# A change to a kernel

A Trainium2 kernel in raw Bass. Each change is traced through the code before it is run; then its result is given, and at the end why.

## The inputs

From the reference program:

~~~python
kernel_name = 'mk_sandwich_d2_jaxref_r8_a6d8a6'
~~~

The reference program's inputs, by name, type and shape:

~~~text
L0_attn_x: float32 [2, 512, 512]
L0_attn_wq: float32 [512, 512]
L0_attn_wk: float32 [512, 512]
L0_attn_wv: float32 [512, 512]
L0_attn_wo: float32 [512, 512]
L0_ffn_gate_w: float32 [1376, 512]
L0_ffn_up_w: float32 [1376, 512]
L0_ffn_down_w: float32 [512, 1376]
L0_ffn_gate_a: float32 [16, 512]
L0_ffn_gate_b: float32 [1376, 16]
L0_ffn_up_a: float32 [16, 512]
L0_ffn_up_b: float32 [1376, 16]
L0_ffn_down_a: float32 [16, 1376]
L0_ffn_down_b: float32 [512, 16]
L1_attn_Win: float32 [64, 512]
L1_attn_bin: float32 [64]
L1_attn_ln1_w: float32 [4, 64]
L1_attn_ln1_b: float32 [4, 64]
L1_attn_phz_re: float32 [4, 64]
L1_attn_phz_im: float32 [4, 64]
L1_attn_lc_re: float32 [4, 64]
L1_attn_lc_im: float32 [4, 64]
L1_attn_sc_lin: float32 [4, 64]
L1_attn_ln2_w: float32 [4, 64]
L1_attn_ln2_b: float32 [4, 64]
L1_attn_W1: float32 [4, 256, 64]
L1_attn_b1: float32 [4, 256]
L1_attn_W2: float32 [4, 64, 256]
L1_attn_b2: float32 [4, 64]
L1_attn_lnl_w: float32 [64]
L1_attn_lnl_b: float32 [64]
L1_attn_Wout: float32 [512, 64]
L1_attn_bout: float32 [512]
L1_ffn_w1: int32 [5504, 64]
L1_ffn_s1: float32 [11008]
L1_ffn_w2: int32 [5504, 64]
L1_ffn_s2: float32 [11008]
L1_ffn_w3: int32 [5504, 64]
L1_ffn_s3: float32 [11008]
~~~

## The kernel

This version passes the check below. Parts that the changes do not touch are left out, as marked.

~~~python
from contextlib import ExitStack
import concourse.bass as bass
from concourse import mybir
F32 = mybir.dt.float32
F32R = mybir.dt.float32r
BF16 = mybir.dt.bfloat16
I32 = mybir.dt.int32
ALU = mybir.AluOpType
ACT = mybir.ActivationFunctionType
AX_X = mybir.AxisListType.X
P = 128
B, S, D = 2, 512, 512
N = B * S
NT = N // P
TB = S // P
KD = D // P
H, HD = 32, 16
NPAIR = H // 2
F = 1376
HT = [(k * P, min(P, F - k * P)) for k in range((F + P - 1) // P)]
GROUPS = [(0, 6), (6, 11)]
RING = 7
RANK = 16
GROUP4 = 64
C = 64
DEPTH, DFF = 4, 256
EPS = 1e-5
def sandwich(nc, a, out):
    es = ExitStack()
    sems = {}
    def sem(name):
        if name not in sems:
            sems[name] = es.enter_context(nc.semaphore(name))
        return sems[name]
    def sb(ctx, name, shape, dt=F32):
        return ctx.enter_context(nc.sbuf_tensor(name, shape, dt))
    with es:
        bank = [es.enter_context(nc.psum_tensor(f"bank{i}", [P, 512], F32)) for i in range(8)]
        x = sb(es, "x", [P, NT, D])
        xt_hi = sb(es, "xt_hi", [P, KD, N], F32R)
        xt_lo = sb(es, "xt_lo", [P, KD, N], F32R)
        y = sb(es, "y", [P, NT, D])
        ident = sb(es, "ident", [P, P])
        ident16 = sb(es, "ident16", [P, P], BF16)
        causal16 = sb(es, "causal16", [P, P], BF16)
# ... lines 46 to 52 left out
        at = ExitStack()
        with at:
            w_hi = sb(at, "w_hi", [P, 3, KD, D], F32R)
            w_lo = sb(at, "w_lo", [P, 3, KD, D], F32R)
            qk = sb(at, "qk", [P, 2, NT, D])
            v = sb(at, "v", [P, NT, D])
            rope_c = sb(at, "rope_c", [P, 2, TB, HD])
            rope_s = sb(at, "rope_s", [P, 2, TB, HD])
            negmax = sb(at, "negmax", [P, B * H * TB])
            esum = sb(at, "esum", [P, B * H * TB])
            einv = sb(at, "einv", [P, B * H * TB])
            with ExitStack() as sub:
                w_raw = sb(sub, "w_raw", [P, KD, D])
                rot_c = sb(sub, "rot_c", [P, 2, D])
                rot_s = sb(sub, "rot_s", [P, 2, D])
            with ExitStack() as sub:
                spread = sb(sub, "spread", [P, 4, 4, P], F32R)
                stack = sb(sub, "stack", [P, 2, 2, D], F32R)
                probs = sb(sub, "probs", [P, 3, D])
                probs_t = sb(sub, "probs_t", [P, 2, D])
                o_hi = sb(sub, "o_hi", [P, 2, KD, P], F32R)
                o_lo = sb(sub, "o_lo", [P, 2, KD, P], F32R)
        with ExitStack() as ff:
# ... lines 76 to 114 left out
            wk = sb(mx, "wk", [P, 10, S])
            g1 = sb(mx, "g1", [P, 4, S])
        block = es.enter_context(nc.Block())
        UNITS = [(b, h, i) for b in range(B) for h in range(H) for i in range(TB)]
        PAIRS = [(b, p) for b in range(B) for p in range(NPAIR)]
        UP = 2 * TB
        COMBOS = ((0, 0), (0, 1), (1, 0))
        XT_LAG = 4
        XT = (xt_hi, xt_lo)
        def hid(m):
            return HT[m][1]
        @block.sync
        def _(sp):
            for t in range(NT):
                sp.dma_start(x[:, t, :], a["x"][t * P:(t + 1) * P, :]).then_inc(sem(f"x_in{t}"), 16)
                if t == 0:
                    sp.dma_start(ident[:, :], a["ident"]).then_inc(sem("consts_in"), 16)
                    sp.dma_start(neghalf[:, :], a["neghalf"]).then_inc(sem("consts_in"), 16)
                    sp.dma_start(rope_c[:, :, :, :], a["rope_c"]).then_inc(sem("consts_in"), 16)
                    sp.dma_start(rope_s[:, :, :, :], a["rope_s"]).then_inc(sem("consts_in"), 16)
                    sp.dma_start(ident16[:, :], a["ident16"]).then_inc(sem("consts_in"), 16)
                    sp.dma_start(causal16[:, :], a["causal16"]).then_inc(sem("consts_in"), 16)
            for j, name in enumerate(("wq", "wk", "wv", "wo")):
                if j:
                    sp.wait_ge(sem("w_split"), j)
                sp.dma_start(w_raw[:, :, :], a[name].rearrange("(k p) n -> p k n", p=P)).then_inc(sem("w_in"), 16)
            sp.wait_ge(sem("w_split"), 4)
            sp.dma_start(w_raw[:, :, :], a["spread"]).then_inc(sem("w_in"), 16)
            def ffn_loads(s):
                sp.wait_ge(sem(f"xt_ready{s}"), NT)
                if s == 1:
                    for r, (na, nb) in enumerate((("gate_bt", "gate_a"), ("up_bt", "up_a"), ("down_a", "down_bt"))):
                        sp.dma_start(lora_a[32 * r:32 * r + RANK, :], a[na]).then_inc(sem("side_in1"), 16)
                        sp.dma_start(lora_b[32 * r:32 * r + RANK, :], a[nb]).then_inc(sem("side_in1"), 16)
                    wgu, wd, raw_gu, raw_d = a["gu_t"], a["down_t"], wgu_raw[:, :, :, :], wd_raw[:, :, :]
                else:
                    for c in range(2):
                        sp.dma_start(s4[32 * c:32 * c + 8, :], a["s13"][c]).then_inc(sem("side_in3"), 16)
                        sp.dma_start(s4sel[32 * c:32 * c + 8, :, :], a["s4sel"]).then_inc(sem("side_in3"), 16)
                        sp.dma_start(s4d[64 * c:64 * c + 43, :], a["s2"]).then_inc(sem("side_in3"), 16)
                        sp.dma_start(s4dsel[64 * c:64 * c + 43, :], a["s4dsel"][c]).then_inc(sem("side_in3"), 16)
                    sp.dma_start(shifts[:, :, :], a["shifts"]).then_inc(sem("side_in3"), 16)
                    wgu, wd = a["w13"], a["w2"]
                    raw_gu, raw_d = wgu_raw[:, :, :, :].bitcast(I32), wd_raw[:, :, :].bitcast(I32)
# ... lines 159 to 178 left out
        def _(pool):
            pool_steps = [0]
            def link(ins):
                pool_steps[0] += 1
                ins.then_inc(sem("pool_step"), 1)
                pool.wait_ge(sem("pool_step"), pool_steps[0])
            def inv_std(n, t, stats, done):
                pool.wait_ge(sem(stats), t + 1)
                link(nc.gpsimd.tensor_scalar(ve[:, n, t:t + 1], mv[:, n, t, 1:2], EPS, None, ALU.add))
                nc.gpsimd.tensor_tensor(rstd[:, n, t:t + 1], ve[:, n, t:t + 1], neghalf[:, 0:1], ALU.pow).then_inc(sem(done), 1)
            def norm_out(s):
                for t in range(NT + 2):
                    if t < NT:
                        inv_std(2 * s + 1, t, f"y_stats{s}", f"y_rstd{s}")
                    if 1 <= t <= NT:
                        u = t - 1
                        pool.wait_ge(sem(f"y_norm{s}"), u + 1)
                        nc.gpsimd.tensor_tensor(x[:, u, :], x[:, u, :], y[:, u, :], ALU.add).then_inc(sem(f"x_sum{s}"), 1)
                    if t >= 2 and s < 3:
                        inv_std(2 * s + 2, t - 2, f"x_stats{s + 1}", f"x_rstd{s + 1}")
            nc.gpsimd.memset(epst[:, :], EPS).then_inc(sem("eps_set"), 1)
            pool.wait_ge(sem("consts_in"), 6 * 16)
            for t in range(NT):
                inv_std(0, t, "x_stats0", "x_rstd0")
            for t in range(NT):
                for j in range(2):
                    u = 2 * t + j
                    pool.wait_ge(sem("rotated"), u + 1)
                    nc.gpsimd.tensor_tensor(qk[:, j, t, :], rot_c[:, j, :], rot_s[:, j, :], ALU.add).then_inc(sem("qk_ready"), 1)
            norm_out(0)
            def ffn(s):
                for v_ in range(len(HT) + 1):
                    if v_ < len(HT):
                        m, n = v_, hid(v_)
                        for g in range(2):
                            pool.wait_ge(sem(f"whi{s}"), 3 * m + g + 1)
                            if m >= 2:
                                pool.wait_ge(sem(f"gu{s}"), 2 * (m - 1))
                            r = 2 * (m % 2) + g
                            nc.gpsimd.tensor_tensor(wgu_lo[:, r, :, 0:n], wgu_raw[:, r, :, 0:n],
                                                    wgu_hi[:, r, :, 0:n].bitcast(F32), ALU.subtract).then_inc(sem(f"wlo{s}"), 1)
                        pool.wait_ge(sem(f"whi{s}"), 3 * m + 3)
                        if m >= RING:
# ... lines 222 to 238 left out
            for l in range(DEPTH):
                pool.wait_ge(sem("mix_silu"), l + 1)
                nc.gpsimd.tensor_tensor(wk[:, 4, :], wk[:, 2, :], sn[:, l, :], ALU.mult).then_inc(sem("sin_mod"), 1)
                pool.wait_ge(sem("sin_scan"), l + 1)
                nc.gpsimd.tensor_tensor(wk[:, 8, :], wk[:, 6, :], sn[:, l, :], ALU.mult).then_inc(sem("sin_demod"), 1)
            norm_out(2)
            ffn(3)
            norm_out(3)
        @block.scalar
        def _(act):
            def xt_tile(s, t):
                if 0 <= t < NT:
                    act.wait_ge(sem(f"xt_psum{s}"), t + 1)
                    nc.scalar.activation(xt_hi[:, :, t * P:(t + 1) * P], bank[6 + t % 2][:, :].rearrange("p (k n) -> p k n", k=KD),
                                         ACT.Copy).then_inc(sem(f"xt_hi{s}"), 1)
            for t in range(NT):
                xt_tile(0, t)
            for j in range(3):
                act.wait_ge(sem("w_in"), 16 * (j + 1))
                nc.scalar.activation(w_hi[:, j, :, :], w_raw[:, :, :], ACT.Copy).then_inc(sem("w_split_hi"), 1)
            for t in range(NT):
                act.wait_ge(sem("proj"), 3 * t + 3)
                nc.scalar.activation(v[:, t, :], bank[(3 * t + 2) % 6][:, :], ACT.Copy).then_inc(sem("v_ready"), 1)
            act.wait_ge(sem("w_in"), 64)
            act.wait_ge(sem("proj"), 3 * NT)
            nc.scalar.activation(w_hi[:, 0, :, :], w_raw[:, :, :], ACT.Copy).then_inc(sem("w_split_hi"), 1)
            act.wait_ge(sem("w_in"), 80)
            act.wait_ge(sem("qk_ready"), 2 * NT)
            nc.scalar.activation(spread[:, :, :, :], w_raw[:, :, :].rearrange("p a (b c) -> p a b c", b=4), ACT.Copy).then_inc(sem("spread_ready"), 1)
            act.wait_ge(sem("spread_ready"), 1)
            def block_hi(n):
                for j in range(2):
                    act.wait_ge(sem("block_psum"), 2 * n + j + 1)
                    nc.scalar.activation(w_hi[:, 1 + n % 2, j, :], bank[6 + j][:, :], ACT.Copy).then_inc(sem("block_hi"), 1)
            def stack_q(g):
                act.wait_ge(sem("stack_psum"), 2 * g + 1)
                nc.scalar.activation(stack[:, g % 2, 0, :], bank[6][:, :], ACT.Copy).then_inc(sem("stack_q"), 1)
            def evac(u):
                i = UNITS[u][2]
                act.wait_ge(sem("pt_psum"), u + 1)
                if u >= 2:
                    act.wait_ge(sem("pv"), u - 1)
                nc.scalar.activation(probs_t[:, u % 2, 0:(i + 1) * P], bank[2 + u % 2][:, 0:(i + 1) * P],
                                     ACT.Copy).then_inc(sem("pt_act"), 1)
            block_hi(0)
            stack_q(0)
            for u, (b, h, i) in enumerate(UNITS):
                g = u // UP
                if u % UP == 1 and (g + 1) % 4 == 0 and g + 1 < len(PAIRS):
                    block_hi((g + 1) // 4)
                if u % UP == 4 and g + 1 < len(PAIRS):
                    stack_q(g + 1)
                act.wait_ge(sem("row_max"), u + 1)
                if u >= 3:
                    act.wait_ge(sem("pt_psum"), u - 2)
                nc.scalar.activation(probs[:, u % 3, 0:(i + 1) * P], bank[u % 2][:, 0:(i + 1) * P], ACT.Exp,
                                     bias=negmax[:, u:u + 1], accum_out=esum[:, u:u + 1]).then_inc(sem("exp"), 1)
                if u >= 1 and (u - 1) % 2 == 1:
                    evac(u - 1)
            evac(len(UNITS) - 1)
            for t in range(NT + XT_LAG + 1):
                if t < NT:
                    act.wait_ge(sem("o_psum"), t + 1)
                    if t >= 2:
                        act.wait_ge(sem("wo_done"), t - 1)
                    nc.scalar.activation(o_hi[:, t % 2, :, :], bank[4 + t % 2][:, :].rearrange("p (k n) -> p k n", k=KD),
                                         ACT.Copy).then_inc(sem("o_hi"), 1)
                if 1 <= t <= NT:
                    act.wait_ge(sem("wo_done"), t)
                    nc.scalar.activation(y[:, t - 1, :], bank[(t - 1) % 2][:, :], ACT.Copy).then_inc(sem("y_ready0"), 1)
                xt_tile(1, t - 1 - XT_LAG)
            def ffn(s):
                def w_high(m):
                    n = hid(m)
                    for g in range(2):
                        r = 2 * (m % 2) + g
                        act.wait_ge(sem(f"wfull{s}"), 3 * m + g + 1)
                        if m >= 2:
                            act.wait_ge(sem(f"gu{s}"), 2 * (m - 1))
                        nc.scalar.activation(wgu_hi[:, r, :, 0:n], wgu_raw[:, r, :, 0:n], ACT.Copy).then_inc(sem(f"whi{s}"), 1)
                def wd_high(m):
                    n = hid(m)
                    act.wait_ge(sem(f"wfull{s}"), 3 * m + 3)
                    if m >= RING:
                        act.wait_ge(sem(f"down{s}"), NT)
                    nc.scalar.activation(wd_hi[0:n, m % RING, :], wd_raw[0:n, m % 2, :], ACT.Copy).then_inc(sem(f"whi{s}"), 1)
# ... lines 325 to 337 left out
                def partial():
                    for t in range(NT):
                        act.wait_ge(sem(f"down{s}"), t + 1)
                        nc.scalar.activation(y[:, t, :], bank[4 + t % 2][:, :], ACT.Copy).then_inc(sem(f"y_part{s}"), 1)
# ... lines 342 to 360 left out
            def mix_norm(n):
                act.wait_ge(sem("centred"), n + 1)
                nc.scalar.activation(wk[:, 0, :], bank[0][:, :], ACT.Square).then_inc(sem("mix_sq"), 1)
                act.wait_ge(sem("mix_var"), n + 1)
                nc.scalar.activation(wk[:, 1, :], bank[1][:, :], ACT.Ln, bias=epst[:, 0:1]).then_inc(sem("mix_ln"), 1)
                act.wait_ge(sem("mix_ln"), n + 1)
                nc.scalar.activation(wk[:, 9, :], wk[:, 1, :], ACT.Exp, scale=-0.5).then_inc(sem("mix_rstd"), 1)
# ... lines 368 to 383 left out
        def _(dve):
            dve_steps = [0]
            def link(ins):
                dve_steps[0] += 1
                ins.then_inc(sem("dve_step"), 1)
                dve.wait_ge(sem("dve_step"), dve_steps[0])
            def stats(n, t, src, done):
                link(nc.vector.bn_stats(bnst[:, :], src))
                nc.vector.bn_aggr(mv[:, n, t, :], bnst[:, :]).then_inc(sem(done), 1)
                dve.wait_ge(sem(done), t + 1)
            def norm_x(s, t):
                dve.wait_ge(sem(f"x_rstd{s}"), t + 1)
                if t >= 2:
                    dve.wait_ge(sem(f"xt_psum{s}"), t - 1)
                nc.vector.tensor_scalar(xn[:, t % 2, :], x[:, t, :], mv[:, 2 * s, t, 0:1], rstd[:, 2 * s, t:t + 1],
                                        ALU.subtract, ALU.mult).then_inc(sem(f"xn{s}"), 1)
            def low_xt(s, t):
                dve.wait_ge(sem(f"xt_hi{s}"), t + 1)
                nc.vector.tensor_tensor(xt_lo[:, :, t * P:(t + 1) * P], bank[6 + t % 2][:, :].rearrange("p (k n) -> p k n", k=KD),
                                        xt_hi[:, :, t * P:(t + 1) * P].bitcast(F32), ALU.subtract).then_inc(sem(f"xt_ready{s}"), 1)
# ... lines 404 to 422 left out
            for t in range(NT + 2):
# ... lines 424 to 428 left out
                if t >= 2:
                    low_xt(0, t - 2)
            def w_low(j, dst):
                dve.wait_ge(sem("w_split_hi"), j + 1)
                nc.vector.tensor_tensor(w_lo[:, dst, :, :], w_raw[:, :, :], w_hi[:, dst, :, :].bitcast(F32),
                                        ALU.subtract).then_inc(sem("w_split"), 1)
            dve.wait_ge(sem("consts_in"), 6 * 16)
            for j in range(3):
                w_low(j, j)
            for t in range(NT):
# ... lines 439 to 453 left out
            w_low(3, 0)
            dve.wait_ge(sem("w_split"), 4)
            dve.wait_ge(sem("spread_ready"), 1)
            def block_lo(n):
                for j in range(2):
                    dve.wait_ge(sem("block_hi"), 2 * n + j + 1)
                    nc.vector.tensor_tensor(w_lo[:, 1 + n % 2, j, :], bank[6 + j][:, :], w_hi[:, 1 + n % 2, j, :].bitcast(F32),
                                            ALU.subtract).then_inc(sem("block_split"), 1)
            def stack_k(g):
                dve.wait_ge(sem("stack_psum"), 2 * g + 2)
                nc.vector.tensor_copy(stack[:, g % 2, 1, :], bank[7][:, :]).then_inc(sem("stack_k"), 1)
            def evac(u):
                i = UNITS[u][2]
                dve.wait_ge(sem("pt_psum"), u + 1)
                if u >= 2:
                    dve.wait_ge(sem("pv"), u - 1)
                nc.vector.tensor_copy(probs_t[:, u % 2, 0:(i + 1) * P], bank[2 + u % 2][:, 0:(i + 1) * P]).then_inc(sem("pt_dve"), 1)
            def finish_pair(g):
                b, p = PAIRS[g]
                dve.wait_ge(sem("exp"), UP * (g + 1))
                dve.wait_ge(sem("pv"), UP * (g + 1))
                link(nc.vector.reciprocal(einv[:, UP * g:UP * g + UP], esum[:, UP * g:UP * g + UP]))
                src = bank[4 + g % 2][:, 0:UP * HD].rearrange("p (h i d) -> p i h d", h=2, i=TB)
                inv = einv[:, UP * g:UP * g + UP].rearrange("p (h i) -> p i h", h=2).unsqueeze(3).to_broadcast([P, TB, 2, HD])
                dst = y[:, TB * b:TB * b + TB, 2 * HD * p:2 * HD * p + 2 * HD].rearrange("p i (h d) -> p i h d", h=2)
                nc.vector.tensor_tensor(dst, src, inv, ALU.mult).then_inc(sem("o_ready"), 1)
            block_lo(0)
            stack_k(0)
            for u, (b, h, i) in enumerate(UNITS):
                g = u // UP
                if u % UP == 1 and (g + 1) % 4 == 0 and g + 1 < len(PAIRS):
                    block_lo((g + 1) // 4)
                if u % UP == 4 and g + 1 < len(PAIRS):
                    stack_k(g + 1)
                dve.wait_ge(sem("scores"), u + 1)
                nc.vector.tensor_reduce(negmax[:, u:u + 1], bank[u % 2][:, 0:(i + 1) * P], AX_X, ALU.max,
                                        negate=True).then_inc(sem("row_max"), 1)
                if u >= 1 and (u - 1) % 2 == 0:
                    evac(u - 1)
                if u % UP == 3 and u // UP:
                    finish_pair(u // UP - 1)
            finish_pair(len(PAIRS) - 1)
            def turned_low(t):
                dve.wait_ge(sem("o_hi"), t + 1)
                nc.vector.tensor_tensor(o_lo[:, t % 2, :, :], bank[4 + t % 2][:, :].rearrange("p (k n) -> p k n", k=KD),
                                        o_hi[:, t % 2, :, :].bitcast(F32), ALU.subtract).then_inc(sem("o_split"), 1)
            norm_out(0, turned_low)
            def ffn(s):
# ... lines 502 to 530 left out
                def hidden(m):
                    n = hid(m)
                    for hf_ in range(2):
                        u = 2 * m + hf_
                        dve.wait_ge(sem(f"silu{s}"), u + 1)
                        if u >= 2:
                            dve.wait_ge(sem(f"h_lo{s}"), u - 1)
                        nc.vector.tensor_tensor(hf[0:n, u % 2, :], sg[0:n, u % 2, :], bank[2 * (u % 2) + 1][0:n, :],
                                                ALU.mult).then_inc(sem(f"h_full{s}"), 1)
# ... lines 540 to 548 left out
                def make_y(t):
                    dve.wait_ge(sem(f"down{s}"), NT + t + 1)
                    dve.wait_ge(sem(f"y_part{s}"), t + 1)
                    nc.vector.tensor_tensor(y[:, t, :], y[:, t, :], bank[4 + t % 2][:, :], ALU.add).then_inc(sem(f"y_ready{s}"), 1)
# ... lines 553 to 557 left out
            PR, PI, LR, LI = 2, 3, 4, 5
# ... lines 559 to 568 left out
            def complex_mul(dc, ds, ac, as_, bc, bs, t1, t2):
                link(nc.vector.tensor_tensor(t1, ac, bc, ALU.mult))
                link(nc.vector.tensor_tensor(t2, as_, bs, ALU.mult))
                link(nc.vector.tensor_tensor(dc, t1, t2, ALU.subtract))
                link(nc.vector.tensor_tensor(t1, ac, bs, ALU.mult))
                link(nc.vector.tensor_tensor(t2, as_, bc, ALU.mult))
                link(nc.vector.tensor_tensor(ds, t1, t2, ALU.add))
# ... lines 576 to 595 left out
            def mix_norm(n):
                dve.wait_ge(sem("mix_rstd"), n + 1)
                nc.vector.tensor_tensor(wk[:, 7, :], bank[0][:, :], wk[:, 9, :], ALU.mult).then_inc(sem("mix_norm"), 1)
# ... lines 599 to 623 left out
            def mixer_y(t):
                dve.wait_ge(sem("mix_out"), t + 1)
                nc.vector.tensor_tensor(y[:, t, :], bank[2 + t % 2][:, :], bout[:, :], ALU.add).then_inc(sem("y_ready2"), 1)
# ... lines 627 to 629 left out
        def _(pe):
            def xt_tile(s, t):
                if 0 <= t < NT:
                    pe.wait_ge(sem(f"xn{s}"), t + 1)
                    if t >= 2:
                        pe.wait_ge(sem(f"xt_ready{s}"), t - 1)
                    for k in range(KD):
                        ins = nc.tensor.transpose(bank[6 + t % 2][:, k * P:(k + 1) * P], xn[:, t % 2, k * P:(k + 1) * P], ident[:, :])
                    ins.then_inc(sem(f"xt_psum{s}"), 1)
            def split_product(dst, lhs, rhs, ks, start=True, stop=True):
                todo = [(k, i, j) for k in ks for i, j in COMBOS]
                for n, (k, i, j) in enumerate(todo):
                    ins = nc.tensor.matmul(dst, lhs(i, k), rhs(j, k), start=start and n == 0, stop=stop and n == len(todo) - 1)
                return ins
            pe.wait_ge(sem("consts_in"), 6 * 16)
            for t in range(NT):
                xt_tile(0, t)
            pe.wait_ge(sem("xt_ready0"), NT)
            W = (w_hi, w_lo)
            for t in range(NT):
                for j in range(3):
# ... lines 651 to 653 left out
                    if t >= 2:
                        pe.wait_ge(sem("v_ready" if j == 2 else "rotated"), t - 1 if j == 2 else 2 * (t - 2) + j + 1)
                    split_product(bank[u % 6][:, :], lambda i, k: XT[i][:, k, t * P:(t + 1) * P],
                                  lambda i, k: W[i][:, j, k, :], range(KD)).then_inc(sem("proj"), 1)
            pe.wait_ge(sem("qk_ready"), 2 * NT)
            pe.wait_ge(sem("v_ready"), NT)
            def turn_block(n):
                b, c = divmod(n, KD)
                if n:
                    pe.wait_ge(sem("stack_q"), 4 * n)
                    pe.wait_ge(sem("stack_k"), 4 * n)
                for j in range(2):
                    for i in range(TB):
                        ins = nc.tensor.transpose(bank[6 + j][:, i * P:(i + 1) * P], qk[:, j, TB * b + i, c * P:(c + 1) * P], ident[:, :])
                    ins.then_inc(sem("block_psum"), 1)
            def stacks(g):
                n = g // 4
                for j in range(2):
                    if g % 4 == 0:
                        pe.wait_ge(sem("block_split"), 2 * n + j + 1)
                    else:
                        pe.wait_ge(sem("stack_k" if j else "stack_q"), g)
                    for part in range(2):
                        ins = nc.tensor.matmul(bank[6 + j][:, :], spread[:, 2 * j + part, g % 4, :], W[part][:, 1 + n % 2, j, :],
                                               start=(part == 0), stop=(part == 1))
                    ins.then_inc(sem("stack_psum"), 1)
            def scores(u):
                b, h, i = UNITS[u]
                g = u // UP
                if u % UP == 0:
                    pe.wait_ge(sem("stack_q"), g + 1)
                    pe.wait_ge(sem("stack_k"), g + 1)
                if u >= 2:
                    pe.wait_ge(sem("exp"), u - 1)
                rows = slice(64 * (h % 2), 64 * (h % 2) + 64)
                dst = bank[u % 2]
                nc.tensor.matmul(dst[:, 0:(i + 1) * P], stack[rows, g % 2, 0, i * P:(i + 1) * P],
                                 stack[rows, g % 2, 1, 0:(i + 1) * P], start=True, stop=False)
                nc.tensor.matmul(dst[:, i * P:(i + 1) * P], ident16[:, :], causal16[:, :], start=False, stop=True).then_inc(sem("scores"), 1)
            def turn(u):
                i = UNITS[u][2]
                pe.wait_ge(sem("exp"), u + 1)
                if u >= 2:
                    pe.wait_ge(sem("pt_dve" if u % 2 == 0 else "pt_act"), (u - 2) // 2 + 1)
                for k in range(i + 1):
                    ins = nc.tensor.transpose(bank[2 + u % 2][:, k * P:(k + 1) * P], probs[:, u % 3, k * P:(k + 1) * P], ident[:, :])
                ins.then_inc(sem("pt_psum"), 1)
            def weighted(u):
                b, h, i = UNITS[u]
                g = u // UP
                pe.wait_ge(sem("pt_dve" if u % 2 == 0 else "pt_act"), u // 2 + 1)
                if u % UP == 0 and g >= 2:
                    pe.wait_ge(sem("o_ready"), g - 1)
                col = (u % UP) * HD
                for k in range(i + 1):
                    ins = nc.tensor.matmul(bank[4 + g % 2][:, col:col + HD], probs_t[:, u % 2, k * P:(k + 1) * P],
                                           v[:, TB * b + k, HD * h:HD * h + HD], start=(k == 0), stop=(k == i))
                ins.then_inc(sem("pv"), 1)
            pe.wait_ge(sem("spread_ready"), 1)
            turn_block(0)
            stacks(0)
            scores(0)
            scores(1)
            for u in range(len(UNITS)):
                g = u // UP
                if u % UP == 0 and (g + 1) % 4 == 0 and g + 1 < len(PAIRS):
                    turn_block((g + 1) // 4)
                if u % UP == 3 and g + 1 < len(PAIRS):
                    stacks(g + 1)
                turn(u)
                if u + 2 < len(UNITS):
                    scores(u + 2)
                if u:
                    weighted(u - 1)
            weighted(len(UNITS) - 1)
            pe.wait_ge(sem("o_ready"), len(PAIRS))
            for t in range(NT + XT_LAG + 1):
                if t < NT:
                    if t >= 2:
# ... lines 733 to 816 left out
            def mix_norm(n):
                pe.wait_ge(sem("h_ready"), n + 1)
                nc.tensor.matmul(bank[0][:, :], cmat[:, :], hm[:, :], start=True, stop=True).then_inc(sem("centred"), 1)
                pe.wait_ge(sem("mix_sq"), n + 1)
                nc.tensor.matmul(bank[1][:, :], bmat[:, :], wk[:, 0, :], start=True, stop=True).then_inc(sem("mix_var"), 1)
# ... lines 822 to 847 left out
def kernel(**inputs):
# ... lines 849 to 853 left out
    A = {k: np.asarray(w) for k, w in inputs.items()}
    f32 = np.float32
    arr = {}
    arr["x"] = A["L0_attn_x"].reshape(N, D)
    for n in ("wq", "wk", "wv", "wo"):
        arr[n] = A["L0_attn_" + n]
# ... lines 860 to 863 left out
    inv = 1.0 / 10000.0 ** (np.arange(0, HD, 2)[:HD // 2].astype(f32) / HD)
# ... lines 865 to 871 left out
    row = np.arange(P)
    copy = row % 64 // HD
    spread = np.zeros((P, 2, 2, 4, P), f32)
    for j, low in enumerate((copy >= 2, copy % 2 == 1)):
        for pair in range(4):
            for r in row:
                spread[2 * HD * pair + HD * (r // 64) + r % HD, j, int(low[r]), pair, r] = 1.0
    arr["spread"] = spread.reshape(P, 4, D)
    arr["gu_t"] = np.stack([A["L0_ffn_gate_w"].T, A["L0_ffn_up_w"].T])
    arr["down_t"] = A["L0_ffn_down_w"].T
    for n in ("gate", "up"):
# ... lines 883 to 885 left out
    arr["down_bt"] = A["L0_ffn_down_b"].T
    def byte_of(w, rows, cols):
        return np.concatenate([w, w], axis=1).reshape(rows, cols).T
    arr["w13"] = np.stack([byte_of(A["L1_ffn_w1"], F, D), byte_of(A["L1_ffn_w3"], F, D)])
# ... lines 890 to 903 left out
        low = ((F * e + np.arange(P)) % P if e < 4 else np.arange(P)) >= GROUP4
# ... lines 905 to 924 left out
    for name, w in arr.items():
        w = np.ascontiguousarray(w)
        arrays["in_" + name] = w
        aps[name] = nc.dram_tensor("in_" + name, w.shape, _mybir.dt.from_np(w.dtype), kind="ExternalInput").ap()
    out = nc.dram_tensor("out", (N, D), F32, kind="ExternalOutput").ap()
# ... lines 930 to 933 left out
~~~

## The check

Each version is built for the chip and then run in the instruction-level simulator with its race detector on. The run must end, and the outputs must be finite and agree with the reference within bounds. A version can fail by a data race, a semaphore race, a deadlock, NaN or inf, wrong values, a read of memory that it has not written, or a refusal by the build. The simulator fills memory that was never written with NaN and refuses most reads of bytes that still belong to an earlier tile.

## Change 1, to the kernel above

~~~diff
--- before.py
+++ after.py
@@ -35,7 +35,9 @@
     def sb(ctx, name, shape, dt=F32):
         return ctx.enter_context(nc.sbuf_tensor(name, shape, dt))
     with es:
-        bank = [es.enter_context(nc.psum_tensor(f"bank{i}", [P, 512], F32)) for i in range(8)]
+        psum = es.enter_context(nc.psum_tensor("psum", [P, 8, 512], F32))
+        bank = [psum[:, i, :] for i in range(8)]
+        PAIRS = [(b, p) for b in range(B) for p in range(NPAIR)]
         x = sb(es, "x", [P, NT, D])
         xt_hi = sb(es, "xt_hi", [P, KD, N], F32R)
         xt_lo = sb(es, "xt_lo", [P, KD, N], F32R)
@@ -55,21 +57,21 @@
             w_hi = sb(at, "w_hi", [P, 3, KD, D], F32R)
             w_lo = sb(at, "w_lo", [P, 3, KD, D], F32R)
             qk = sb(at, "qk", [P, 2, NT, D])
-            v = sb(at, "v", [P, NT, D])
+            v = sb(at, "v", [P, NT, H, HD + 1])
             rope_c = sb(at, "rope_c", [P, 2, TB, HD])
             rope_s = sb(at, "rope_s", [P, 2, TB, HD])
-            negmax = sb(at, "negmax", [P, B * H * TB])
-            esum = sb(at, "esum", [P, B * H * TB])
-            einv = sb(at, "einv", [P, B * H * TB])
+            negmax = sb(at, "negmax", [P, len(PAIRS), TB, 2])
+            einv = sb(at, "einv", [P, len(PAIRS), 2, TB])
+            k_one = sb(at, "k_one", [P, 1])
             with ExitStack() as sub:
                 w_raw = sb(sub, "w_raw", [P, KD, D])
                 rot_c = sb(sub, "rot_c", [P, 2, D])
                 rot_s = sb(sub, "rot_s", [P, 2, D])
             with ExitStack() as sub:
                 spread = sb(sub, "spread", [P, 4, 4, P], F32R)
-                stack = sb(sub, "stack", [P, 2, 2, D], F32R)
-                probs = sb(sub, "probs", [P, 3, D])
-                probs_t = sb(sub, "probs_t", [P, 2, D])
+                probs = sb(sub, "probs", [P, 3, 2, S])
+                max_row = sb(sub, "max_row", [P, TB, P], F32R)
+                ident_r = sb(sub, "ident_r", [P, P], F32R)
                 o_hi = sb(sub, "o_hi", [P, 2, KD, P], F32R)
                 o_lo = sb(sub, "o_lo", [P, 2, KD, P], F32R)
         with ExitStack() as ff:
@@ -115,12 +117,33 @@
             wk = sb(mx, "wk", [P, 10, S])
             g1 = sb(mx, "g1", [P, 4, S])
         block = es.enter_context(nc.Block())
-        UNITS = [(b, h, i) for b in range(B) for h in range(H) for i in range(TB)]
-        PAIRS = [(b, p) for b in range(B) for p in range(NPAIR)]
-        UP = 2 * TB
+        ONE, TWO, TURN, PV, PLACE, KEYS, QUERIES = range(7)
+        FRACTION = HD + 1
+        NPR = len(PAIRS)
+        PERIODS = []
+        for g in range(-2, NPR):
+            todo = [(ONE, g + 1, 3), (TWO, g, 0), (TURN, (g + 2) // 4, 0), (ONE, g + 1, 2), (TWO, g, 1), (ONE, g + 1, 1), (ONE, g + 1, 0),
+                    (TWO, g, 2), (PV, g, 0), (PLACE, g + 1, 0), (TWO, g, 3), (PV, g, 1), (KEYS, g + 2, 0), (PV, g, 2),
+                    (QUERIES, g + 2, 0), (PV, g, 3)]
+            PERIODS += [(what, p, i) for what, p, i in todo
+                        if (0 <= p < NPR if what != TURN else (g + 2) % 4 == 0 and g + 2 < NPR)]
+        RINGED = [e for e in PERIODS if e[0] in (ONE, TWO, TURN)]
+        nth = {}
+        for what in (ONE, TWO, TURN):
+            for n, e in enumerate([e for e in RINGED if e[0] == what]):
+                nth[e] = n
+        ring = {e: n % 3 for n, e in enumerate(RINGED)}
+        def pair_of_banks(e):
+            return psum[:, 2 * ring[e]:2 * ring[e] + 2, :]
         COMBOS = ((0, 0), (0, 1), (1, 0))
         XT_LAG = 4
         XT = (xt_hi, xt_lo)
+        def k_stack(g):
+            return w_hi[:, 1 + g % 3 // 2, 2 + g % 3 % 2, :]
+        def q_stack(g):
+            return w_hi[:, 2, 3, :]
+        def q_less_max(g):
+            return w_lo[:, 1, 2 + g % 2, :]
         def hid(m):
             return HT[m][1]
         @block.sync
@@ -134,6 +157,7 @@
                     sp.dma_start(rope_s[:, :, :, :], a["rope_s"]).then_inc(sem("consts_in"), 16)
                     sp.dma_start(ident16[:, :], a["ident16"]).then_inc(sem("consts_in"), 16)
                     sp.dma_start(causal16[:, :], a["causal16"]).then_inc(sem("consts_in"), 16)
+                    sp.dma_start(k_one[:, :], a["k_one"]).then_inc(sem("consts_in"), 16)
             for j, name in enumerate(("wq", "wk", "wv", "wo")):
                 if j:
                     sp.wait_ge(sem("w_split"), j)
@@ -197,7 +221,8 @@
                     if t >= 2 and s < 3:
                         inv_std(2 * s + 2, t - 2, f"x_stats{s + 1}", f"x_rstd{s + 1}")
             nc.gpsimd.memset(epst[:, :], EPS).then_inc(sem("eps_set"), 1)
-            pool.wait_ge(sem("consts_in"), 6 * 16)
+            nc.gpsimd.memset(v[:, :, :, HD:HD + 1], 1.0).then_inc(sem("v_ones"), 1)
+            pool.wait_ge(sem("consts_in"), 7 * 16)
             for t in range(NT):
                 inv_std(0, t, "x_stats0", "x_rstd0")
             for t in range(NT):
@@ -258,7 +283,8 @@
                 nc.scalar.activation(w_hi[:, j, :, :], w_raw[:, :, :], ACT.Copy).then_inc(sem("w_split_hi"), 1)
             for t in range(NT):
                 act.wait_ge(sem("proj"), 3 * t + 3)
-                nc.scalar.activation(v[:, t, :], bank[(3 * t + 2) % 6][:, :], ACT.Copy).then_inc(sem("v_ready"), 1)
+                nc.scalar.activation(v[:, t, :, 0:HD], bank[(3 * t + 2) % 6][:, :].rearrange("p (h d) -> p h d", h=H),
+                                     ACT.Copy).then_inc(sem("v_ready"), 1)
             act.wait_ge(sem("w_in"), 64)
             act.wait_ge(sem("proj"), 3 * NT)
             nc.scalar.activation(w_hi[:, 0, :, :], w_raw[:, :, :], ACT.Copy).then_inc(sem("w_split_hi"), 1)
@@ -266,36 +292,24 @@
             act.wait_ge(sem("qk_ready"), 2 * NT)
             nc.scalar.activation(spread[:, :, :, :], w_raw[:, :, :].rearrange("p a (b c) -> p a b c", b=4), ACT.Copy).then_inc(sem("spread_ready"), 1)
             act.wait_ge(sem("spread_ready"), 1)
-            def block_hi(n):
-                for j in range(2):
-                    act.wait_ge(sem("block_psum"), 2 * n + j + 1)
-                    nc.scalar.activation(w_hi[:, 1 + n % 2, j, :], bank[6 + j][:, :], ACT.Copy).then_inc(sem("block_hi"), 1)
-            def stack_q(g):
-                act.wait_ge(sem("stack_psum"), 2 * g + 1)
-                nc.scalar.activation(stack[:, g % 2, 0, :], bank[6][:, :], ACT.Copy).then_inc(sem("stack_q"), 1)
-            def evac(u):
-                i = UNITS[u][2]
-                act.wait_ge(sem("pt_psum"), u + 1)
-                if u >= 2:
-                    act.wait_ge(sem("pv"), u - 1)
-                nc.scalar.activation(probs_t[:, u % 2, 0:(i + 1) * P], bank[2 + u % 2][:, 0:(i + 1) * P],
-                                     ACT.Copy).then_inc(sem("pt_act"), 1)
-            block_hi(0)
-            stack_q(0)
-            for u, (b, h, i) in enumerate(UNITS):
-                g = u // UP
-                if u % UP == 1 and (g + 1) % 4 == 0 and g + 1 < len(PAIRS):
-                    block_hi((g + 1) // 4)
-                if u % UP == 4 and g + 1 < len(PAIRS):
-                    stack_q(g + 1)
-                act.wait_ge(sem("row_max"), u + 1)
-                if u >= 3:
-                    act.wait_ge(sem("pt_psum"), u - 2)
-                nc.scalar.activation(probs[:, u % 3, 0:(i + 1) * P], bank[u % 2][:, 0:(i + 1) * P], ACT.Exp,
-                                     bias=negmax[:, u:u + 1], accum_out=esum[:, u:u + 1]).then_inc(sem("exp"), 1)
-                if u >= 1 and (u - 1) % 2 == 1:
-                    evac(u - 1)
-            evac(len(UNITS) - 1)
+            nc.scalar.activation(ident_r[:, :], ident[:, :], ACT.Copy).then_inc(sem("ident_r"), 1)
+            for e in PERIODS:
+                what, g, i = e
+                if what == TURN:
+                    act.wait_ge(sem("block_psum"), g + 1)
+                    nc.scalar.activation(w_hi[:, 1 + g % 2, 0:2, :], pair_of_banks(e), ACT.Copy).then_inc(sem("block_hi"), 1)
+                elif what == TWO:
+                    act.wait_ge(sem("scores_t"), nth[e] + 1)
+                    if nth[e] >= 3:
+                        act.wait_ge(sem("pv"), nth[e] - 2)
+                    nc.scalar.activation(probs[:, nth[e] % 3, :, 0:(TB - i) * P], pair_of_banks(e)[:, :, 0:(TB - i) * P],
+                                         ACT.Exp).then_inc(sem("exp"), 1)
+                elif what == PLACE:
+                    act.wait_ge(sem("placed"), g + 1)
+                    nc.scalar.activation(q_less_max(g), bank[6][:, :], ACT.Copy).then_inc(sem("q_less_max"), 1)
+                elif what == KEYS:
+                    act.wait_ge(sem("keys_psum"), g + 1)
+                    nc.scalar.activation(k_stack(g), bank[6][:, :], ACT.Identity, bias=k_one[:, 0:1]).then_inc(sem("k_stack"), 1)
             for t in range(NT + XT_LAG + 1):
                 if t < NT:
                     act.wait_ge(sem("o_psum"), t + 1)
@@ -432,7 +446,7 @@
                 dve.wait_ge(sem("w_split_hi"), j + 1)
                 nc.vector.tensor_tensor(w_lo[:, dst, :, :], w_raw[:, :, :], w_hi[:, dst, :, :].bitcast(F32),
                                         ALU.subtract).then_inc(sem("w_split"), 1)
-            dve.wait_ge(sem("consts_in"), 6 * 16)
+            dve.wait_ge(sem("consts_in"), 7 * 16)
             for j in range(3):
                 w_low(j, j)
             for t in range(NT):
@@ -454,45 +468,40 @@
             w_low(3, 0)
             dve.wait_ge(sem("w_split"), 4)
             dve.wait_ge(sem("spread_ready"), 1)
-            def block_lo(n):
-                for j in range(2):
-                    dve.wait_ge(sem("block_hi"), 2 * n + j + 1)
-                    nc.vector.tensor_tensor(w_lo[:, 1 + n % 2, j, :], bank[6 + j][:, :], w_hi[:, 1 + n % 2, j, :].bitcast(F32),
-                                            ALU.subtract).then_inc(sem("block_split"), 1)
-            def stack_k(g):
-                dve.wait_ge(sem("stack_psum"), 2 * g + 2)
-                nc.vector.tensor_copy(stack[:, g % 2, 1, :], bank[7][:, :]).then_inc(sem("stack_k"), 1)
-            def evac(u):
-                i = UNITS[u][2]
-                dve.wait_ge(sem("pt_psum"), u + 1)
-                if u >= 2:
-                    dve.wait_ge(sem("pv"), u - 1)
-                nc.vector.tensor_copy(probs_t[:, u % 2, 0:(i + 1) * P], bank[2 + u % 2][:, 0:(i + 1) * P]).then_inc(sem("pt_dve"), 1)
+            nc.vector.memset(max_row[:, :, :].bitcast(F32), 0.0).then_inc(sem("max_row_zero"), 1)
+            dve.wait_ge(sem("max_row_zero"), 1)
             def finish_pair(g):
                 b, p = PAIRS[g]
-                dve.wait_ge(sem("exp"), UP * (g + 1))
-                dve.wait_ge(sem("pv"), UP * (g + 1))
-                link(nc.vector.reciprocal(einv[:, UP * g:UP * g + UP], esum[:, UP * g:UP * g + UP]))
-                src = bank[4 + g % 2][:, 0:UP * HD].rearrange("p (h i d) -> p i h d", h=2, i=TB)
-                inv = einv[:, UP * g:UP * g + UP].rearrange("p (h i) -> p i h", h=2).unsqueeze(3).to_broadcast([P, TB, 2, HD])
-                dst = y[:, TB * b:TB * b + TB, 2 * HD * p:2 * HD * p + 2 * HD].rearrange("p i (h d) -> p i h d", h=2)
-                nc.vector.tensor_tensor(dst, src, inv, ALU.mult).then_inc(sem("o_ready"), 1)
-            block_lo(0)
-            stack_k(0)
-            for u, (b, h, i) in enumerate(UNITS):
-                g = u // UP
-                if u % UP == 1 and (g + 1) % 4 == 0 and g + 1 < len(PAIRS):
-                    block_lo((g + 1) // 4)
-                if u % UP == 4 and g + 1 < len(PAIRS):
-                    stack_k(g + 1)
-                dve.wait_ge(sem("scores"), u + 1)
-                nc.vector.tensor_reduce(negmax[:, u:u + 1], bank[u % 2][:, 0:(i + 1) * P], AX_X, ALU.max,
-                                        negate=True).then_inc(sem("row_max"), 1)
-                if u >= 1 and (u - 1) % 2 == 0:
-                    evac(u - 1)
-                if u % UP == 3 and u // UP:
-                    finish_pair(u // UP - 1)
-            finish_pair(len(PAIRS) - 1)
+                dve.wait_ge(sem("pv"), TB * (g + 1))
+                src = bank[7][:, (g % 2) * 8 * FRACTION:(g % 2 + 1) * 8 * FRACTION].rearrange("p (h i d) -> p h i d", h=2, i=TB)
+                link(nc.vector.reciprocal(einv[:, g, :, :], src[:, :, :, HD]))
+                for h in range(2):
+                    dst = y[:, TB * b:TB * b + TB, HD * (2 * p + h):HD * (2 * p + h + 1)]
+                    ins = nc.vector.tensor_tensor(dst, src[:, h, :, 0:HD], einv[:, g, h, :].unsqueeze(2).to_broadcast([P, TB, HD]), ALU.mult)
+                ins.then_inc(sem("o_ready"), 1)
+            for e in PERIODS:
+                what, g, i = e
+                if what == TURN:
+                    dve.wait_ge(sem("block_hi"), g + 1)
+                    nc.vector.tensor_tensor(w_lo[:, 1 + g % 2, 0:2, :], pair_of_banks(e), w_hi[:, 1 + g % 2, 0:2, :].bitcast(F32),
+                                            ALU.subtract).then_inc(sem("block_split"), 1)
+                elif what == ONE:
+                    dve.wait_ge(sem("scores"), nth[e] + 1)
+                    nc.vector.tensor_reduce(negmax[:, g, i, :], pair_of_banks(e)[:, :, 0:(i + 1) * P], AX_X, ALU.max,
+                                            negate=True).then_inc(sem("row_max"), 1)
+                    if i == 3 and g >= 2:
+                        finish_pair(g - 2)
+                    if i == 0:
+                        dve.wait_ge(sem("row_max"), TB * (g + 1))
+                        rows = max_row[:, :, :].rearrange("p i (h r) -> p i h r", h=2)
+                        link(nc.vector.tensor_copy(rows[:, :, :, 3 * HD], negmax[:, g, :, :]))
+                        nc.vector.tensor_tensor(rows[:, :, :, 3 * HD + 1], negmax[:, g, :, :], rows[:, :, :, 3 * HD].bitcast(F32),
+                                                ALU.subtract).then_inc(sem("max_row"), 1)
+                elif what == QUERIES:
+                    dve.wait_ge(sem("queries_psum"), g + 1)
+                    nc.vector.tensor_copy(q_stack(g), bank[6][:, :]).then_inc(sem("q_stack"), 1)
+            for g in range(NPR - 2, NPR):
+                finish_pair(g)
             def turned_low(t):
                 dve.wait_ge(sem("o_hi"), t + 1)
                 nc.vector.tensor_tensor(o_lo[:, t % 2, :, :], bank[4 + t % 2][:, :].rearrange("p (k n) -> p k n", k=KD),
@@ -641,7 +650,7 @@
                 for n, (k, i, j) in enumerate(todo):
                     ins = nc.tensor.matmul(dst, lhs(i, k), rhs(j, k), start=start and n == 0, stop=stop and n == len(todo) - 1)
                 return ins
-            pe.wait_ge(sem("consts_in"), 6 * 16)
+            pe.wait_ge(sem("consts_in"), 7 * 16)
             for t in range(NT):
                 xt_tile(0, t)
             pe.wait_ge(sem("xt_ready0"), NT)
@@ -657,76 +666,76 @@
                                   lambda i, k: W[i][:, j, k, :], range(KD)).then_inc(sem("proj"), 1)
             pe.wait_ge(sem("qk_ready"), 2 * NT)
             pe.wait_ge(sem("v_ready"), NT)
-            def turn_block(n):
-                b, c = divmod(n, KD)
-                if n:
-                    pe.wait_ge(sem("stack_q"), 4 * n)
-                    pe.wait_ge(sem("stack_k"), 4 * n)
-                for j in range(2):
-                    for i in range(TB):
-                        ins = nc.tensor.transpose(bank[6 + j][:, i * P:(i + 1) * P], qk[:, j, TB * b + i, c * P:(c + 1) * P], ident[:, :])
+            pe.wait_ge(sem("spread_ready"), 1)
+            pe.wait_ge(sem("v_ones"), 1)
+            pe.wait_ge(sem("ident_r"), 1)
+            def ring_free(e):
+                n = RINGED.index(e)
+                if n >= 3:
+                    what = RINGED[n - 3]
+                    pe.wait_ge(sem({ONE: "row_max", TWO: "exp", TURN: "block_split"}[what[0]]), nth[what] + 1)
+            def spread_block(g, j, done):
+                for part in range(2):
+                    ins = nc.tensor.matmul(bank[6][:, :], spread[:, 2 * j + part, g % 4, :], W[part][:, 1 + g // 4 % 2, j, :],
+                                           start=(part == 0), stop=(part == 1))
+                ins.then_inc(sem(done), 1)
+            def masked(dst, lhs, rhs, diagonal, mask, unit):
+                for h in range(2):
+                    rows = slice(64 * h, 64 * h + 64)
+                    nc.tensor.matmul(dst[:, h, :], lhs[rows, :], rhs[rows, :], start=True, stop=False)
+                for h in range(2):
+                    ins = nc.tensor.matmul(dst[:, h, diagonal:diagonal + P], mask, unit, start=False, stop=True)
+                return ins
+            for e in PERIODS:
+                what, g, i = e
+                if what == TURN:
+                    b, c = divmod(g, KD)
+                    ring_free(e)
+                    for j in range(2):
+                        for t in range(TB):
+                            ins = nc.tensor.transpose(pair_of_banks(e)[:, j, t * P:(t + 1) * P], qk[:, j, TB * b + t, c * P:(c + 1) * P],
+                                                      ident[:, :])
                     ins.then_inc(sem("block_psum"), 1)
-            def stacks(g):
-                n = g // 4
-                for j in range(2):
-                    if g % 4 == 0:
-                        pe.wait_ge(sem("block_split"), 2 * n + j + 1)
-                    else:
-                        pe.wait_ge(sem("stack_k" if j else "stack_q"), g)
-                    for part in range(2):
-                        ins = nc.tensor.matmul(bank[6 + j][:, :], spread[:, 2 * j + part, g % 4, :], W[part][:, 1 + n % 2, j, :],
-                                               start=(part == 0), stop=(part == 1))
-                    ins.then_inc(sem("stack_psum"), 1)
-            def scores(u):
-                b, h, i = UNITS[u]
-                g = u // UP
-                if u % UP == 0:
-                    pe.wait_ge(sem("stack_q"), g + 1)
-                    pe.wait_ge(sem("stack_k"), g + 1)
-                if u >= 2:
-                    pe.wait_ge(sem("exp"), u - 1)
-                rows = slice(64 * (h % 2), 64 * (h % 2) + 64)
-                dst = bank[u % 2]
-                nc.tensor.matmul(dst[:, 0:(i + 1) * P], stack[rows, g % 2, 0, i * P:(i + 1) * P],
-                                 stack[rows, g % 2, 1, 0:(i + 1) * P], start=True, stop=False)
-                nc.tensor.matmul(dst[:, i * P:(i + 1) * P], ident16[:, :], causal16[:, :], start=False, stop=True).then_inc(sem("scores"), 1)
-            def turn(u):
-                i = UNITS[u][2]
-                pe.wait_ge(sem("exp"), u + 1)
-                if u >= 2:
-                    pe.wait_ge(sem("pt_dve" if u % 2 == 0 else "pt_act"), (u - 2) // 2 + 1)
-                for k in range(i + 1):
-                    ins = nc.tensor.transpose(bank[2 + u % 2][:, k * P:(k + 1) * P], probs[:, u % 3, k * P:(k + 1) * P], ident[:, :])
-                ins.then_inc(sem("pt_psum"), 1)
-            def weighted(u):
-                b, h, i = UNITS[u]
-                g = u // UP
-                pe.wait_ge(sem("pt_dve" if u % 2 == 0 else "pt_act"), u // 2 + 1)
-                if u % UP == 0 and g >= 2:
-                    pe.wait_ge(sem("o_ready"), g - 1)
-                col = (u % UP) * HD
-                for k in range(i + 1):
-                    ins = nc.tensor.matmul(bank[4 + g % 2][:, col:col + HD], probs_t[:, u % 2, k * P:(k + 1) * P],
-                                           v[:, TB * b + k, HD * h:HD * h + HD], start=(k == 0), stop=(k == i))
-                ins.then_inc(sem("pv"), 1)
-            pe.wait_ge(sem("spread_ready"), 1)
-            turn_block(0)
-            stacks(0)
-            scores(0)
-            scores(1)
-            for u in range(len(UNITS)):
-                g = u // UP
-                if u % UP == 0 and (g + 1) % 4 == 0 and g + 1 < len(PAIRS):
-                    turn_block((g + 1) // 4)
-                if u % UP == 3 and g + 1 < len(PAIRS):
-                    stacks(g + 1)
-                turn(u)
-                if u + 2 < len(UNITS):
-                    scores(u + 2)
-                if u:
-                    weighted(u - 1)
-            weighted(len(UNITS) - 1)
-            pe.wait_ge(sem("o_ready"), len(PAIRS))
+                elif what == KEYS:
+                    pe.wait_ge(sem("block_split"), g // 4 + 1)
+                    if g:
+                        pe.wait_ge(sem("q_less_max"), g)
+                    spread_block(g, 1, "keys_psum")
+                elif what == QUERIES:
+                    pe.wait_ge(sem("k_stack"), g + 1)
+                    spread_block(g, 0, "queries_psum")
+                elif what == ONE:
+                    ring_free(e)
+                    if i == 3:
+                        pe.wait_ge(sem("q_stack"), g + 1)
+                    n = (i + 1) * P
+                    masked(pair_of_banks(e)[:, :, 0:n], q_stack(g)[:, i * P:n], k_stack(g)[:, 0:n], i * P,
+                           ident16[:, :], causal16[:, :]).then_inc(sem("scores"), 1)
+                elif what == PLACE:
+                    pe.wait_ge(sem("max_row"), g + 1)
+                    for t in range(TB):
+                        ins = nc.tensor.matmul(bank[6][:, t * P:(t + 1) * P], max_row[:, t, :], ident_r[:, :], start=False, stop=True,
+                                               skip_group_check=True)
+                    ins.then_inc(sem("placed"), 1)
+                elif what == TWO:
+                    ring_free(e)
+                    if i == 0:
+                        pe.wait_ge(sem("q_less_max"), g + 1)
+                    masked(pair_of_banks(e)[:, :, 0:(TB - i) * P], k_stack(g)[:, i * P:(i + 1) * P], q_less_max(g)[:, i * P:S], 0,
+                           causal16[:, :], ident16[:, :]).then_inc(sem("scores_t"), 1)
+                else:
+                    b, p = PAIRS[g]
+                    pe.wait_ge(sem("exp"), TB * g + i + 1)
+                    if i == 0 and g >= 2:
+                        pe.wait_ge(sem("o_ready"), g - 1)
+                    for h in range(2):
+                        for t in range(i, TB):
+                            col = ((g % 2) * 8 + h * TB + t) * FRACTION
+                            ins = nc.tensor.matmul(bank[7][:, col:col + FRACTION], probs[:, (TB * g + i) % 3, h, (t - i) * P:(t - i + 1) * P],
+                                                   v[:, TB * b + i, 2 * p + h, :], start=(i == 0 and h == 0 and t == 0), stop=(i == t),
+                                                   skip_group_check=True)
+                    ins.then_inc(sem("pv"), 1)
+            pe.wait_ge(sem("o_ready"), NPR)
             for t in range(NT + XT_LAG + 1):
                 if t < NT:
                     if t >= 2:
@@ -872,10 +881,11 @@
     row = np.arange(P)
     copy = row % 64 // HD
     spread = np.zeros((P, 2, 2, 4, P), f32)
-    for j, low in enumerate((copy >= 2, copy % 2 == 1)):
+    for j, low in enumerate((copy == 2, copy == 1)):
         for pair in range(4):
-            for r in row:
+            for r in row[copy < 3]:
                 spread[2 * HD * pair + HD * (r // 64) + r % HD, j, int(low[r]), pair, r] = 1.0
+    arr["k_one"] = np.isin(row % 64, (3 * HD, 3 * HD + 1)).astype(f32)[:, None]
     arr["spread"] = spread.reshape(P, 4, D)
     arr["gu_t"] = np.stack([A["L0_ffn_gate_w"].T, A["L0_ffn_up_w"].T])
     arr["down_t"] = A["L0_ffn_down_w"].T
~~~

### Trace

1. Hunks in order.
- PSUM: one tensor `psum` [P, 8, 512]; `bank[i]` becomes a slice; `PAIRS` moves up.
- Attention buffers: `v` gains a 17th column per head; `esum`, `stack` and `probs_t` go; `k_one`, `max_row` and `ident_r` come; `probs` is [P, 3, 2, S].
- Schedule: `PERIODS`, a ring of three bank pairs (banks 0-5), and stacks inside `w_hi`/`w_lo`.
- sync: a seventh `consts_in` DMA.
- Pool: memset of ones, `v_ones`.
- ACT: `v` copy strided; loop for TURN, TWO, PLACE, KEYS.
- DVE: `finish_pair` from bank 7; loop for TURN, ONE, QUERIES.
- PE: new loop; bank 6 for stacks, bank 7 for PV.
- Host: spread for three copies, `k_one`.

2. Space and aliasing. The second sub-scope needs 8192 (`spread`) + 12288 (`probs`) + 2048 + 512 + 4096 + 4096 = 31232 bytes, against 34816 before. `v` grows from 16384 to 17408 while `esum` frees 1024. `max_row` starts 20480 bytes into the sub-scope, past the 16384 bytes of `w_raw`, `rot_c` and `rot_s`. `probs` covers the rot buffers, but ACT passes `act.wait_ge(sem("qk_ready"), 2 * NT)` first. Space and aliasing hold.

3. Constants. Seven DMAs give 112, and the printed waits ask for `7 * 16`. ACT reads `ident` and `k_one` without its own wait, yet it has passed `proj`, which PE raises only after its 7 * 16 wait. The ones in `v` and the ACT copy touch separate columns, and PE waits `v_ones` and `v_ready`.

4. Stacks in bank 6. Period -2 runs TURN 0, KEYS 0, QUERIES 0; period -1 runs ONE(0, 3..0), PLACE 0, KEYS 1, QUERIES 1. Does PLACE 0, with `start=False`, land on the query product? Nothing writes bank 6 between QUERIES 0 and PLACE 0, and QUERIES set the written-bits on all 512 columns, so it adds. DVE's read for `q_stack` is finished because ONE at i=3 waits `q_stack` >= g+1. KEYS 1 waits `q_less_max` >= 1, and QUERIES waits `k_stack`. Every pair of accesses to bank 6 is ordered.

5. Slot reuse. `k_stack(g+2)` overwrites `k_stack(g-1)`, last read by TWO(g-1, 3), which PE runs before KEYS g+2. `q_stack(g+2)` replaces g+1, read by ONE(g+1, *) earlier in the same period. `q_less_max(g+1)` replaces g-1, whose TWO reads came in the previous period. `max_row` for g+1 is written after `scores` of ONE(g+1, 0), which PE issues after PLACE g. Matmuls complete in program order by the Trainium skill's TensorE page, so these hold.

6. The ring and deadlock. Period g runs ONE3, TWO0, ONE2, TWO1, ONE1, ONE0, TWO2, TWO3. `ring_free` looks three entries back: ONE0 waits for `row_max` of ONE2, and TWO2 for `exp` of TWO1. Exp n waits `pv` >= n-2; for TWO(g, 3) that is 4g+1, given by PV(g, 0), which PE issues before TWO3. DVE's `row_max` wait of 4(g+1) at i=0 equals the ONEs completed. No cycle is found.

7. Values. Copies 0-2 carry hi*hi, hi*lo and lo*hi; rows 48 and 49 of K are 1 and those of Q are 0 in ONE, then hold negmax high and low parts in TWO. TWO's mask, `causal16` stationary with `ident16` moving, gives the transposed mask at column 0, the diagonal block. The seventeenth column of PV sums the probabilities. The arithmetic is the intended softmax.

8. PV flags. `start` is true once per pair, at i=0, h=0, t=0. It clears bits across all of bank 7, but pair g-1 is fully accumulated by then; its data stay. The remaining columns overwrite at i=0 and add for t >= i. Correct.

9. Bank 7 between engines. The old code used `bank[4 + g % 2]`, so DVE normalised one bank while PE filled another. Now `col = ((g % 2) * 8 + h * TB + t) * FRACTION` puts both parities in bank 7: columns 0-135 and 136-271. The Trainium skill's PSUM page says a TensorE write and a VectorE read in one bank and quadrant collide even at disjoint columns. So is `finish_pair(g-1)` ordered before PV(g, 0)? PV's own wait is `o_ready` >= g-1, which covers only `finish_pair(g-2)`.

10. Middle trip, g=10. DVE runs `finish_pair(9)` after the reduction of ONE(11, 3), then ONE(11, 2). PE, before ONE(11, 0), waits for `row_max` of ONE(11, 2). VectorE's queue is strict FIFO, so that increment comes after `finish_pair(9)`, and PV(10, 0) follows ONE(11, 0). The middle is ordered by this side route.

11. Last trip, g=31. ONE(32, *) is filtered out, so the side route disappears. `finish_pair(29)` runs in ONE(31, 3), period 30; `finish_pair(30)` is left to the final loop and waits `pv` >= 124, the end of PV(30, 3). PE enters period 31 with TWO0, TWO1, TWO2, PV0. TWO0 waits for `row_max` of ONE(31, 0), which precedes `finish_pair(30)` on DVE; TWO1 waits for `exp` of TWO(30, 2), and TWO2 for `exp` of TWO(30, 3). PV(31, 0) waits `exp` >= 125 and `o_ready` >= 30, and thirty counts mean pairs 0 to 29.
ACT's exps wait only for `scores_t` and `pv`. No edge from `finish_pair(30)` to PV(31, *) exists. DVE may read bank 7 columns 0-135 in all four quadrants while PE writes columns 136-271 there.

12. Operands. ACT and DVE read two banks in one access pattern, each matmul stays inside one bank, and row halves 0-63 and 64-127 go to different banks. `reciprocal` and `tensor_tensor` each take one PSUM input. `max_row` is cleared through an F32 bitcast; the Trainium skill does not say whether the builder objects.

13. Weighing. Bank 6, the ring, the values and the space hold. The one fault found is at the tail: `finish_pair(30)` against PV(31, 0) to PV(31, 3) in bank 7, unordered on every schedule, though the columns are disjoint and actual overlap depends on timing. The forecast is a reported bank conflict; the doubt is whether the detector works by bank or only by bytes.

Verdict before the run: it fails with a data race (chance of passing: 36 in 100).

### Result

The version failed with a data race.

~~~text
PsumBankConflict: PSUM bank conflict (core 0): PE WRITE(psum) and the earlier DVE READ(psum) both use PSUM bank 7, partitions 0-31, and nothing orders them: the earlier instruction is DVE instruction #410 and engine PE is only synchronized with DVE instructions through #407.
Prior Instruction I-2847 : DVE TensorTensor out=[dt.float32@y_set+2512:[[4096, 128], [512, 4], [1, 16]]] in=[dt.float32@psum_set+3652:[[4096, 128], [17, 4], [1, 16]], dt.float32@einv_set+244:[[256, 128], [1, 4], [0, 16]]] op=AluOpType.mult  update:S[o_ready]++1
Current Instruction I-7105 :  PE Matmult wait:S[o_ready]>=30 out=[dt.float32@psum_set+3720:[[4096, 128], [1, 17]]] in=[dt.float32@v_set+2686:[[4352, 128], [1, 17]], dt.float32@probs_set+1024:[[3072, 128], [1, 128]]] start_tensor_calc=True stop_tensor_calc=True tile_size=(128, 128) tile_position=(0, 0) 
~~~

## Trying a fix

Step 11 found this: DVE #410, reading `psum_set+3652`, is the h=1 multiply of `finish_pair(30)`; PE's write at `psum_set+3720` is the first of PV(31, 0). Its `o_ready` >= 30 covers only pairs 0 to 29. PV(g, 0) has to await `finish_pair(g - 1)`.

~~~diff
--- before.py
+++ after.py
@@ -727,6 +727,6 @@
                     b, p = PAIRS[g]
                     pe.wait_ge(sem("exp"), TB * g + i + 1)
-                    if i == 0 and g >= 2:
-                        pe.wait_ge(sem("o_ready"), g - 1)
+                    if i == 0 and g >= 1:
+                        pe.wait_ge(sem("o_ready"), g)
                     for h in range(2):
                         for t in range(i, TB):
~~~

PV(g, 0) now waits for `o_ready` >= g, so no write to bank 7 can meet the previous pair's reads. A deadlock is the new risk: `finish_pair(g-1)` needs `pv` >= 4g, already issued in period g-1, and the ONE(g+1, 3) before it on DVE is issued earlier in period g. For g=31 the final loop supplies count 31. Only a fault later than period 31 could still show. Chance of passing: 87 in 100.

The patched version passed the check.

The run confirms the cure in the simulator; the patched version was not run on a chip. For g from 1 to 30 the wait repeats the order that `row_max` already gave; at g=31 it gives up the overlap of PV(31, 0) with `finish_pair(30)`. The forecast's "Only a fault later than period 31" is too narrow: TWO(31, 3), PV(31, 1) to PV(31, 3) and the value comparison were also still unproven.

## Why change 1 failed

The deciding rule, from the message and the Trainium skill's PSUM page, goes by bank and quadrant, so disjoint columns do not help. Before the change, `bank[4 + g % 2]` kept neighbouring pairs in different banks. A chip could be harmed too (not run): that page measures colliding reads as wrong data with `PSUM_COLLISION` raised, if the two overlap in time.

The trace in hindsight. The forecast was right. Step 11 decided it, after steps 9 and 10 set out the side route through `row_max`. The result settles the doubt in step 13: the detector goes by bank and partitions, since columns 68 to 134 and 136 to 152 do not meet. The build also accepted the F32 bitcast clear left open in step 12. The patched version's pass bears out step 13 that the tail was the one fault the check would find.

To carry over. When accumulators that alternated between two PSUM banks are packed into one, recheck each write's wait against the previous group's reader by bank and quadrant. Trace the last group especially, where ordering lent by the next group's work disappears.
